# A change to a kernel

A Trainium2 kernel in Tile for eight cores. Each change is traced through the code before it is run; then its result is given, and at the end why.

## The inputs

From the reference program:

~~~python
kernel_name = 'mk_audio_tower_d2_tok_audfeat512_r4_1dc763'
~~~

The reference program's inputs, by name, type and shape, before any split over the cores:

~~~text
x: bfloat16 [64, 256, 64]
L0_tok_weight: bfloat16 [128, 192]
L0_tok_bias: bfloat16 [1, 128]
L0_attn_W_v: bfloat16 [128, 128]
L0_attn_W_theta: bfloat16 [128, 128]
L0_ffn_Wq: bfloat16 [1024, 128]
L0_ffn_bq: bfloat16 [1024]
L0_ffn_keys: bfloat16 [8, 2, 128, 64]
L0_ffn_w_down_embed: bfloat16 [16384, 128]
L0_ffn_w_up_embed: bfloat16 [16384, 128]
L1_attn_Wq: bfloat16 [128, 512]
L1_attn_Wk: bfloat16 [128, 512]
L1_attn_Wv: bfloat16 [128, 512]
L1_attn_Wo: bfloat16 [512, 128]
L1_attn_bo: bfloat16 [128]
L1_ffn_attn_w: bfloat16 [128, 1]
L1_ffn_attn_b: bfloat16 [1]
L1_ffn_gate_w: bfloat16 [128, 8]
L1_ffn_gate_b: bfloat16 [8]
L1_ffn_w1: bfloat16 [8, 128, 512]
L1_ffn_b1: bfloat16 [8, 512]
L1_ffn_w2: bfloat16 [8, 512, 128]
L1_ffn_b2: bfloat16 [8, 128]
~~~

## The kernel

This version passes the check below. Parts that the changes do not touch are left out, as marked.

~~~python
import numpy as np
import ml_dtypes
import concourse.bass as bass
import concourse.tile as tile
from concourse import mybir
BF = mybir.dt.bfloat16
F32 = mybir.dt.float32
I32 = mybir.dt.int32
U32 = mybir.dt.uint32
ALU = mybir.AluOpType
ACTF = mybir.ActivationFunctionType
AX = mybir.AxisListType
PSUM = bass.MemoryType.PSUM
DRAM = bass.MemoryType.DRAM
B, S, D = 8, 85, 128
N = B * S
HALF = 4 * S
CP, CH = 12, 8
DT = [(0, 106), (106, 106), (212, 106), (318, 108)]
GT = [(425, 128), (552, 128)]
DEND = 425
GXB = 108 * 128 * 2
GROUPS = [(5, 8), (0, 5)]
POSTS = [(5, 8), (2, 5), (0, 2)]
SETS = [(2, 8), (0, 2)]
GMAX = 5 * S
TX = 108
def input_shard_spec():
    return {"x": (("core_a", "core_b", "hbm"), None, None)}
class K:
    def __init__(self, tc, ins, outs):
        self.tc, self.nc, self.ins, self.outs = tc, tc.nc, ins, outs
    def const(self, arr, dt, name, back=False):
        nc = self.nc
        t = self.wt(list(arr.shape), dt, name) if back else self.wp.tile(list(arr.shape), dt, name=name)
        src = nc.inline_tensor(arr, name="c_" + name)
        eng = nc.sync if back else nc.scalar
        eng.dma_start(out=t[:], in_=src[tuple(slice(None) for _ in arr.shape)])
        return t
    def pin(self):
        self.nc.scalar.preload_act_table_set("natural_log_exp_and_others")
    def bankpair(self):
        return self.psX.tile([128, 2, 512], F32, name="px2")
    def bank(self, dt=F32):
        return self.psM.tile([128, 512 if dt == F32 else 1024], dt, name="pm")
    def sbank(self, dt=F32):
        return self.bank(dt) if self.side_m else self.bankc(dt)
    def scratch(self, dt=F32):
        return self.psY.tile([128, 512 if dt == F32 else 1024], dt, name="py")
    def bankc(self, dt=F32):
        return self.psC.tile([128, 512 if dt == F32 else 1024], dt, name="pc")
    def layernorm(self, h, out, lo, hi):
        nc = self.nc
        n = hi - lo
        hb = self.lp.tile([128, GMAX], BF, name="ln_hb")
# ... lines 56 to 60 left out
        xc = self.lp.tile([128, GMAX], F32, name="ln_xc")
        nc.vector.tensor_tensor(out=xc[:, 0:n], in0=h[:, lo:hi], in1=mp[:, 0:n], op=ALU.subtract)
        yield 1
        sq = self.lp.tile([128, GMAX], BF, name="ln_hb")
# ... lines 65 to 69 left out
        rs = self.lp.tile([128, GMAX], F32, name="ln_rs")
# ... lines 71 to 75 left out
    def run(self):
        tc, nc, ins = self.tc, self.nc, self.ins
        from contextlib import ExitStack
        with ExitStack() as es:
            P = lambda **k: es.enter_context(tc.tile_pool(**k))
            T = dict(reuse_waits="tile")
# ... lines 82 to 91 left out
            with ExitStack() as ds:
                D = lambda **k: ds.enter_context(tc.tile_pool(**k))
# ... lines 94 to 107 left out
            with tc.tile_pool(name="bw", bufs=1, **T) as self.bw, tc.tile_pool(name="bs", bufs=4, **T) as self.sp, tc.tile_pool(name="bs2", bufs=2, **T) as self.sq, ExitStack() as pst:
# ... lines 109 to 111 left out
    def bwt(self, shape, dt, name):
        return self.bw.tile(shape, dt, name=name)
    def wt(self, shape, dt, name):
        size = int(np.prod(shape[1:])) * (2 if dt == BF else 4)
        t = self.wa.tile(shape, dt, name=name, offset=self.wo)
        self.wo += (size + 31) // 32 * 32
        assert self.wo <= 32768
        return t
    def fa(self, shape, dt, name):
        size = int(np.prod(shape[1:])) * (2 if dt == BF else 4)
        t = self.ap.tile(shape, dt, name=name, offset=self.fo)
        self.fo += (size + 31) // 32 * 32
        assert self.fo <= GXB
        return t
    def at(self, shape, dt, name, off):
        return self.ap.tile(shape, dt, name=name, offset=off)
    def step(self):
        live = []
        for c in self.live:
            if next(c, None) is not None:
                live.append(c)
        self.live = live
        if self.gchunks and self.gpos <= self.clock and not self.live:
            self.start_chunk()
    def start_chunk(self):
        c = self.gather_chunk(*self.gchunks.pop(0))
        next(c)
        self.live.append(c)
        self.gpos += 7.8
    def flush(self, n):
        while self.gchunks and self.gchunks[0][0] < n:
            self.clock = max(self.clock, self.gpos)
            self.step()
        while self.live:
            self.step()
    def psum(self, stack, tag, x, m, c, y=0):
        for n, b in (("psX", x), ("psM", m), ("psC", c), ("psY", y)):
            if b:
                setattr(self, n, stack.enter_context(self.tc.tile_pool(name=n + tag, bufs=b, space=PSUM, reuse_waits="tile")))
    def setup(self):
# ... lines 152 to 165 left out
        self.onesd = wp.tile([128, 128], BF, name="onesd")
        nc.vector.memset(self.onesd[:], 1.0 / 128)
        self.ones = wp.tile([128, GMAX], BF, name="ones")
        nc.vector.memset(self.ones[:], 1.0)
        self.eps = wp.tile([128, 1], F32, name="eps")
# ... lines 171 to 177 left out
        self.codes = wp.tile([128, 128], I32, name="codes")
        nc.gpsimd.iota(self.codes[:], [[1, 128]], base=0, channel_multiplier=0)
        self.identf = self.const(np.eye(128).astype(np.float32), F32, "identf")
        self.wdn, self.wu = [], self.pw.tile([128, 128, 128], BF, name="wu")
# ... lines 182 to 189 left out
        self.awk = wp.tile([128, 512], BF, name="awk")
        self.xn1 = wp.tile([128, N], BF, name="xn1")
        self.ek0 = wp.tile([128, 4, 3 * S], BF, name="ek0")
        self.table = self.dp.tile([16384, 256], BF, name="table")
        self.iota = self.pw.tile([128, 128, CP], BF, name="iota")
        nc.gpsimd.iota(self.iota[:], [[1, 128], [0, CP]], base=0, channel_multiplier=0, allow_small_or_imprecise_dtypes=True)
    def load_back(self):
        nc, ins = self.nc, self.ins
        bf = ml_dtypes.bfloat16
        def row(name, n, src):
            t = self.wt([1, n], BF, name=name)
            nc.sync.dma_start(out=t[:], in_=src)
            return t
# ... lines 203 to 227 left out
        nc.sync.dma_start(out=self.w1[:], in_=ins["L1_ffn_w1"].rearrange("e d h -> d e h"))
        self.w2 = self.wt([128, 32, 128], BF, name="w2")
        nc.sync.dma_start(out=self.w2[:], in_=ins["L1_ffn_w2"].rearrange("e (c p) o -> p (e c) o", p=128))
        self.gbb = self.wt([128, 8], F32, "gbb")
        self.awb = self.wt([128, 128], BF, "awb")
        self.fabr = self.wt([1, 128], BF, "fabr")
        self.xn2 = self.wt([128, N], BF, "xn2")
        self.gates = self.wt([128, 8, 2], F32, "gates")
        self.pick = self.wt([128, 8, 2], U32, "pick")
    def back_weights(self):
        nc = self.nc
        pa = self.bank()
        nc.tensor.matmul(pa[:, 0:128], self.faw[:], self.ones[0:1, 0:128], start=True, stop=True)
        nc.vector.tensor_copy(out=self.awb[:], in_=pa[:, 0:128])
        nc.vector.tensor_copy(out=self.fabr[:], in_=self.fab[:].to_broadcast([1, 128]))
        nc.tensor.matmul(pa[:, 128:136], self.ones[0:1, 0:128], self.fgb[:], start=True, stop=True)
        nc.vector.tensor_copy(out=self.gbb[:], in_=pa[:, 128:136])
    def front_weights(self):
# ... lines 246 to 257 left out
        self.h = self.wp.tile([128, N], F32, name="h")
        self.q = self.wp.tile([128, N], BF, name="q")
# ... lines 260 to 262 left out
    def front(self, hf):
# ... lines 264 to 281 left out
        for _ in self.layernorm(h, xn, lo, hi):
# ... lines 283 to 297 left out
        for j in range(4):
# ... lines 299 to 301 left out
            nc.tensor.matmul(o, kv[:, j, :], xn[:, b * S:b * S + S], start=False, stop=True)
        nc.vector.tensor_tensor(out=h[:, lo:hi], in0=h[:, lo:hi], in1=po[:, 0:HALF], op=ALU.add)
        yield
        for _ in self.layernorm(h, q, lo, hi):
            yield
        yield
    def peer_weights(self):
# ... lines 309 to 318 left out
        M = self.pw.tile([128, 8, 2, 128], BF, name="M")
        bias = self.pw.tile([1, 8, 2, 128], BF, name="bias")
# ... lines 321 to 339 left out
    def build_tables(self):
        nc = self.nc
        tv = self.table[:, :].rearrange("(i j) (s d) -> i j s d", j=128, s=2)
        self.wdT = self.wa.tile([128, 128, 128], BF, name="wdT", offset=0)
        for c in range(8):
            js = slice(c * 16, c * 16 + 16)
            il = self.at([128, 16, 2, 128], BF, "il%d" % (c % 2), GXB + 32768 + 8192 * (c % 2))
            nc.gpsimd.tensor_copy(out=il[:, :, 0, :], in_=self.wdn[c][:])
            nc.gpsimd.tensor_copy(out=il[:, :, 1, :], in_=self.wu[:, js, :])
            nc.gpsimd.dma_start(out=tv[:, js, :, :], in_=il[:])
        nc.sync.dma_start(out=self.awk[:], in_=self.ins["L1_attn_Wk"][:, :])
    def wdt_unit(self, c):
        nc = self.nc
        pt = self.psX.tile([128, 2048], BF, name="px2")
        for j in range(16):
            nc.tensor.transpose(pt[:, j * 128:(j + 1) * 128], self.wdn[c][:, j, :], self.identb[:])
        dst, src = self.wdT[:, c * 16:c * 16 + 16, :], pt[:].rearrange("p (a b) -> p a b", b=128)
        if c % 2:
            nc.scalar.copy(dst, src)
        else:
            nc.vector.tensor_copy(out=dst, in_=src)
    def route(self, n0, T, ex):
        nc, sp = self.nc, self.sp
        Mf = self.M[:].rearrange("d h c e -> d (h c e)")
        bf = self.bias[:].rearrange("d h c e -> d (h c e)")
        v = sp.tile([128, 8, 2, 8], F32, name="v16")
        def scores(j):
            ps = self.scratch()
            nc.tensor.matmul(ps[0:T, :], self.q[:, n0:n0 + T], Mf[:, j * 512:(j + 1) * 512], start=True, stop=False)
            nc.tensor.matmul(ps[0:T, :], self.ones[0:1, 0:T], bf[:, j * 512:(j + 1) * 512], start=False, stop=True)
            return ps
        nxt = scores(0)
        for j in range(4):
            yield 1
            ps = nxt
            sc = sp.tile([128, 4, 128], I32, name="sc")
            nc.vector.scalar_tensor_tensor(out=sc[0:T], in0=ps[0:T, :].bitcast(I32).rearrange("p (a b) -> p a b", a=4), scalar=-128, in1=self.codes[0:T].unsqueeze(1).to_broadcast([T, 4, 128]), op0=ALU.bitwise_and, op1=ALU.bitwise_or)
            for g in range(4):
                nc.vector.max(out=v[0:T, j * 2 + g // 2, g % 2, :], in_=sc[0:T, g, :].bitcast(F32))
            if j < 3:
                nxt = scores(j + 1)
        yield 1
        c1 = sp.tile([128, 8, 8], I32, name="c1")
        c2 = sp.tile([128, 8, 8], I32, name="c2")
        nc.vector.tensor_scalar(out=c1[0:T], in0=v[0:T, :, 0, :].bitcast(I32), scalar1=127, scalar2=7, op0=ALU.bitwise_and, op1=ALU.logical_shift_left)
        nc.vector.tensor_scalar(out=c2[0:T], in0=v[0:T, :, 1, :].bitcast(I32), scalar1=127, scalar2=None, op0=ALU.bitwise_and)
        sm = sp.tile([128, 8, 20], F32, name="sm")
        cc = sp.tile([128, 8, 20], I32, name="cc")
        for (a0, na, nb, o) in ((0, 1, 8, 0), (1, 1, 4, 8), (2, 2, 2, 12), (4, 4, 1, 16)):
            shp = [T, 8, na, nb]
            def bc(ap_a, ap_b):
                return ap_a.unsqueeze(3).to_broadcast(shp), ap_b.unsqueeze(2).to_broadcast(shp)
            if na == 1:
                A = lambda t: t.to_broadcast([T, 8, nb])
                sa, sb = v[0:T, :, 0, a0:a0 + 1].to_broadcast([T, 8, nb]), v[0:T, :, 1, 0:nb]
                ca, cb = c1[0:T, :, a0:a0 + 1].to_broadcast([T, 8, nb]), c2[0:T, :, 0:nb]
                so, co = sm[0:T, :, o:o + nb], cc[0:T, :, o:o + nb]
            elif nb == 1:
                sa, sb = v[0:T, :, 0, a0:a0 + na], v[0:T, :, 1, 0:1].to_broadcast([T, 8, na])
                ca, cb = c1[0:T, :, a0:a0 + na], c2[0:T, :, 0:1].to_broadcast([T, 8, na])
                so, co = sm[0:T, :, o:o + na], cc[0:T, :, o:o + na]
            else:
                sa, sb = bc(v[0:T, :, 0, a0:a0 + na], v[0:T, :, 1, 0:nb])
                ca, cb = bc(c1[0:T, :, a0:a0 + na], c2[0:T, :, 0:nb])
                so = sm[0:T, :, o:o + 4].rearrange("p h (a b) -> p h a b", a=na)
                co = cc[0:T, :, o:o + 4].rearrange("p h (a b) -> p h a b", a=na)
            nc.vector.tensor_tensor(out=so, in0=sa, in1=sb, op=ALU.add)
            nc.vector.tensor_tensor(out=co, in0=ca, in1=cb, op=ALU.bitwise_or)
        nc.vector.scalar_tensor_tensor(out=sm[0:T].bitcast(I32), in0=sm[0:T].bitcast(I32), scalar=-16384, in1=cc[0:T], op0=ALU.bitwise_and, op1=ALU.bitwise_or)
        yield 1
        top = sp.tile([128, 8, 8], F32, name="top")
        for hh in range(8):
            nc.vector.max(out=top[0:T, hh, :], in_=sm[0:T, hh, :])
        code = self.ip.tile([128, 8, 8], I32, name="code%d" % n0)
        nc.vector.tensor_scalar(out=code[0:T], in0=top[0:T].bitcast(I32), scalar1=16383, scalar2=None, op0=ALU.bitwise_and)
        nc.vector.tensor_scalar(out=top[0:T].bitcast(I32), in0=top[0:T].bitcast(I32), scalar1=-16384, scalar2=8192, op0=ALU.bitwise_and, op1=ALU.bitwise_or)
        nc.vector.tensor_tensor(out=ex[0:T], in0=top[0:T], in1=top[0:T, :, 0:1].to_broadcast([T, 8, 8]), op=ALU.subtract)
        self.code = code
    def soft(self, name, n):
        nc = self.nc
        ex = self.ip.tile([128, n, 8, 8], F32, name="ex" + name)
        nc.gpsimd.memset(ex[:], 0.0)
        return ex
    def softmax(self, ex, n):
        nc = self.nc
        nc.scalar.activation(out=ex[:], in_=ex[:], func=ACTF.Exp)
        es = self.sp.tile([128, n, 8], F32, name="es%d" % n)
        nc.vector.tensor_reduce(out=es[:], in_=ex[:], axis=AX.X, op=ALU.add)
        nc.vector.reciprocal(out=es[:], in_=es[:])
        wt = self.sp.tile([128, n, 64], BF, name="wt%d" % n)
        nc.vector.tensor_tensor(out=wt[:].rearrange("p r (h k) -> p r h k", h=8), in0=ex[:], in1=es[:].unsqueeze(3).to_broadcast([128, n, 8, 8]), op=ALU.mult)
        return wt
    def gather_idx(self, n0, T, code):
        nc, sp = self.nc, self.sp
        P = T // 2
        cw = sp.tile([128, 64], F32, name="cw")
        nc.vector.tensor_copy(out=cw[0:T, :].rearrange("p (h k) -> p h k", h=8), in_=code[0:T])
        pt = self.scratch()
        nc.tensor.transpose(pt[0:64, 0:T], cw[0:T, :], self.identf[0:T, 0:T])
        idx = self.ip.tile([128, 64], U32, name="idx%d" % n0)
        pv = pt[0:64, 0:T].rearrange("p (a t) -> p a t", t=2)
        for t in range(2):
            nc.vector.tensor_copy(out=idx[t * 64:t * 64 + 64, 0:P], in_=pv[:, :, t])
        return idx
    def gather_wm(self, n0, T, wt, idx):
        nc, sp = self.nc, self.sp
        P = T // 2
        wm = self.ip.tile([128, 64, 2], BF, name="wm%d" % n0)
        nc.vector.memset(wm[:], 0.0)
        pt = self.scratch(BF)
        nc.tensor.transpose(pt[0:64, 0:T], wt[0:T, :], self.identb[0:T, 0:T])
        pv = pt[0:64, 0:T].rearrange("p (a t) -> p a t", t=2)
        for t in range(2):
            nc.vector.tensor_copy(out=wm[t * 64:t * 64 + 64, 0:P, t], in_=pv[:, :, t])
        skip = 1 if n0 == GT[1][0] else 0
        return [(n0 + 2 * c0, min(CH, P - c0), idx, wm, c0, skip if c0 == 0 else 0) for c0 in range(0, P, CH)]
    def gather_chunk(self, n0, n, idx, wm, c0, skip):
        nc = self.nc
        g = self.gp.tile([128, CH, 256], BF, name="g")
        for j in range(n):
            off = bass.IndirectOffsetOnAxis(ap=idx[:, c0 + j:c0 + j + 1], axis=0)
            if n0 == GT[0][0]:
                nc.gpsimd.indirect_dma_start(out=g[:, j, 0:128], out_offset=None, in_=self.ins["L0_ffn_w_down_embed"][:, :], in_offset=off)
                nc.gpsimd.indirect_dma_start(out=g[:, j, 128:256], out_offset=None, in_=self.ins["L0_ffn_w_up_embed"][:, :], in_offset=off)
            else:
                nc.gpsimd.indirect_dma_start(out=g[:, j, :], out_offset=None, in_=self.table[:, :], in_offset=off)
        pg = self.bank(BF)
        for j in range(n):
            nc.tensor.transpose(pg[:, j * 128:(j + 1) * 128], g[:, j, 0:128], self.identb[:])
        gt = self.gt2.tile([128, CH, 128], BF, name="gt")
# ... lines 470 to 473 left out
        for j in range(n):
            nc.tensor.matmul(px[:, 2 * j:2 * j + 2], gt[:, j, :], self.q[:, n0 + 2 * j:n0 + 2 * j + 2], start=True, stop=True)
        ge = self.gt2.tile([128, 2 * CH], BF, name="ge")
        if self.in_back:
            x = self.gt2.tile([128, 2 * CH], F32, name="gex")
            u = self.gt2.tile([128, 2 * CH], F32, name="geu")
            x, u = x[:, 0:2 * n], u[:, 0:2 * n]
            nc.vector.tensor_copy(out=x, in_=px)
            nc.vector.tensor_tensor(out=u, in0=x, in1=x, op=ALU.mult)
            nc.vector.tensor_scalar(out=u, in0=u, scalar1=0.044715, scalar2=1.0, op0=ALU.mult, op1=ALU.add)
            nc.vector.tensor_tensor(out=u, in0=u, in1=x, op=ALU.mult)
            nc.scalar.activation(out=u, in_=u, func=ACTF.Exp, scale=-2.0 * float(np.sqrt(2.0 / np.pi)))
            nc.vector.tensor_scalar(out=u, in0=u, scalar1=1.0, scalar2=None, op0=ALU.add)
            nc.vector.reciprocal(out=u, in_=u)
            nc.vector.tensor_tensor(out=ge[:, 0:2 * n], in0=u, in1=x, op=ALU.mult)
        else:
            nc.scalar.activation(out=ge[:, 0:2 * n], in_=px, func=ACTF.Gelu_apprx_tanh)
        yield 1
        V = self.gt2.tile([128, 2 * CH], BF, name="V")
        nc.vector.tensor_tensor(out=V[:, 0:2 * n], in0=ge[:, 0:2 * n], in1=wm[:, c0:c0 + n, :].rearrange("p a t -> p (a t)"), op=ALU.mult)
        yield 1
        for j in range(n):
            nc.tensor.matmul(po[:, 2 * j:2 * j + 2], g[:, j, 128:256], V[:, 2 * j:2 * j + 2], start=True, stop=True)
        hv = self.h[:, n0 + skip:n0 + 2 * n]
        nc.vector.tensor_tensor(out=hv, in0=hv, in1=po[:, skip:], op=ALU.add)
    def dense_ij(self, n0, T, code):
        nc, sp = self.nc, self.sp
        P = T // 2
        ij = sp.tile([128, 2, 64], I32, name="ij")
        cf = code[0:T].rearrange("p h k -> p (h k)")
        nc.vector.tensor_scalar(out=ij[0:T, 0, :], in0=cf, scalar1=7, scalar2=None, op0=ALU.logical_shift_right)
        nc.vector.tensor_scalar(out=ij[0:T, 1, :], in0=cf, scalar1=127, scalar2=None, op0=ALU.bitwise_and)
        cw = sp.tile([128, 2, 64], BF, name="cwb")
        nc.vector.tensor_copy(out=cw[0:T], in_=ij[0:T])
        pt = self.scratch(BF)
        nc.tensor.transpose(pt[:, 0:T], cw[0:T].rearrange("p a b -> p (a b)"), self.identb[0:T, 0:T])
        ijw = self.ip.tile([128, 3, 64], BF, name="ijw%d" % n0)
        for k in range(2):
            pv = pt[k * 64:k * 64 + 64, 0:T].rearrange("p (a t) -> p a t", t=2)
            for t in range(2):
                nc.vector.tensor_copy(out=ijw[t * 64:t * 64 + 64, k, 0:P], in_=pv[:, :, t])
        return ijw
    def dense_w(self, T, wt, ijw):
        nc = self.nc
        P = T // 2
        pt = self.scratch(BF)
        nc.tensor.transpose(pt[0:64, 0:T], wt[0:T, :], self.identb[0:T, 0:T])
        pv = pt[0:64, 0:T].rearrange("p (a t) -> p a t", t=2)
        for t in range(2):
            nc.vector.tensor_copy(out=ijw[t * 64:t * 64 + 64, 2, 0:P], in_=pv[:, :, t])
    def dense_x(self, n0, T, gx):
        nc = self.nc
        for j0 in range(0, 128, 4):
            ps = self.scratch()
            for j in range(4):
                nc.tensor.matmul(ps[:, j * T:(j + 1) * T], self.wdT[:, j0 + j, :], self.q[:, n0:n0 + T], start=True, stop=True)
            nc.scalar.activation(out=gx[:, 0:T, j0:j0 + 4].rearrange("p n j -> p j n"), in_=ps[:, 0:4 * T].rearrange("p (j n) -> p j n", n=T), func=ACTF.Gelu_apprx_tanh)
            yield 1
    def onehot(self, k, c0):
        nc = self.nc
        cn = min(CP, DT[k][1] // 2 - c0)
        u = self.nu % 2
        self.nu += 1
        A = self.at([128, 128, CP], BF, "ohA%d" % u, 2 * GXB + 3072 * u)
        Bm = self.at([128, 128, CP], BF, "ohB%d" % u, 2 * GXB + 6144 + 3072 * u)
        bc = lambda m: self.ijw[k][:, m, c0:c0 + cn].unsqueeze(1).to_broadcast([128, 128, cn])
        io = self.iota[:, :, 0:cn]
        self.AB = A, Bm
        nc.vector.tensor_tensor(out=A[:, :, 0:cn], in0=io, in1=bc(0), op=ALU.is_equal)
        yield
        nc.vector.tensor_tensor(out=A[:, :, 0:cn], in0=A[:, :, 0:cn], in1=bc(2), op=ALU.mult)
        yield
        nc.vector.tensor_tensor(out=Bm[:, :, 0:cn], in0=io, in1=bc(1), op=ALU.is_equal)
    def g_matmul(self, k, c0, g0, n, AB):
        A, Bm = AB
        pg = self.bankpair()
        for j in range(n):
            for t in range(2):
                pr = slice(t * 64, t * 64 + 64)
                self.nc.tensor.matmul(pg[:, t, j * 128:(j + 1) * 128], A[pr, :, g0 + j], Bm[pr, :, g0 + j], start=True, stop=True)
        return pg
    def g_evac(self, pg, n, direct):
        src = pg[:, :, 0:n * 128].rearrange("p t (j e) -> p j t e", e=128)
        if direct:
            return src
        self.ng = (self.ng + 1) % 3
        gs = self.at([128, 8, 128], BF, "gs%d" % self.ng, 2 * GXB + 12288 + 2048 * self.ng)
        self.nc.scalar.copy(gs[:, 0:2 * n, :].rearrange("p (j t) e -> p j t e", t=2), src)
        return gs[:, 0:2 * n, :]
    def g_apply(self, src, k, c0, g0, n, direct):
        r0 = 2 * (c0 + g0)
        gv = self.gx[k][:, r0:r0 + 2 * n, :]
        if direct:
            gv = gv.rearrange("p (j t) e -> p j t e", t=2)
        self.nc.vector.tensor_tensor(out=gv, in0=src, in1=gv, op=ALU.mult)
    def up(self, k):
        nc = self.nc
        n0, T = DT[k]
        po = self.bankc()
        for j in range(128):
            nc.tensor.matmul(po[:, 0:T], self.wu[:, j, :], self.gx[k][:, 0:T, j], start=(j == 0), stop=(j == 127))
            if j % 8 == 7:
                yield 1
        m = min(T, DEND - n0)
        nc.vector.tensor_tensor(out=self.h[:, n0:n0 + m], in0=self.h[:, n0:n0 + m], in1=po[:, 0:m], op=ALU.add)
    def late_routes(self):
        ex = self.soft("l", 3)
        yield from self.route(*GT[1], ex[:, 0])
        idx = self.gather_idx(*GT[1], self.code)
        yield 1
        for m in (2, 3):
            yield from self.route(*DT[m], ex[:, m - 1])
            self.ijw.append(self.dense_ij(*DT[m], self.code))
            yield 1
        wt = self.softmax(ex, 3)
        yield 1
        self.gchunks += self.gather_wm(*GT[1], wt[:, 0, :], idx)
        yield 1
        for m in (2, 3):
            self.dense_w(DT[m][1], wt[:, m - 1, :], self.ijw[m])
            yield 1
    def dense(self):
        nc, tc = self.nc, self.tc
        E = mybir.EngineType
        self.in_back = False
        self.gchunks, self.live = [], []
        self.clock = self.gpos = 0.0
        self.nu = self.ng = 0
        ex = self.soft("e", 3)
        ijw = self.ijw = []
        gx = self.gx = [None] * 4
        gx[0] = gx[2] = self.at([128, TX, 128], BF, "gx0", 0)
        xg = self.dense_x(*DT[0], gx[0])
        def xunits():
            for c in range(8):
                self.wdt_unit(c)
                yield
            for _ in xg:
                yield
        xu = xunits()
        with tc.manual_schedule(engines={E.PE}):
            for _ in self.route(*GT[0], ex[:, 2]):
                next(xu, None)
                next(xu, None)
            idx = self.gather_idx(*GT[0], self.code)
            for k in range(2):
                for _ in self.route(*DT[k], ex[:, k]):
                    for _ in range(3):
                        next(xu, None)
                ijw.append(self.dense_ij(*DT[k], self.code))
            wt = self.softmax(ex, 3)
            for k in range(2):
                self.dense_w(DT[k][1], wt[:, k, :], ijw[k])
            self.gchunks += self.gather_wm(*GT[0], wt[:, 2, :], idx)
            for _ in xu:
                pass
        gx[1] = gx[3] = self.at([128, TX, 128], BF, "gx1", GXB)
        late = self.late_routes()
        with tc.manual_schedule(engines={E.PE, E.Activation, E.DVE}):
            chunks = [(k, c0) for k, t in enumerate(DT) for c0 in range(0, t[1] // 2, CP)]
            for _ in self.onehot(*chunks[0]):
                pass
            AB = {chunks[0]: self.AB}
            groups = []
            for ci, (k, c0) in enumerate(chunks):
                cn = min(CP, DT[k][1] // 2 - c0)
                groups += [(ci, k, c0, g0, min(4, cn - g0)) for g0 in range(0, cn, 4)]
            per = [sum(1 for g in groups if g[1] == k) for k in range(len(DT))]
            oh, ohk, prev = None, None, None
            ups, x2, done, pos = [], self.dense_x(*DT[1], gx[1]), 0, 0
            m = 1
            pg = self.g_matmul(*groups[0][1:], AB[chunks[0]])
            for i, (ci, k, c0, g0, n) in enumerate(groups):
                if g0 == 0:
                    if oh is not None:
                        for _ in oh:
                            pass
                    oh = None
                    if ci + 1 < len(chunks):
                        oh, ohk = self.onehot(*chunks[ci + 1]), chunks[ci + 1]
                        next(oh)
                        AB[ohk] = self.AB
                src = self.g_evac(pg, n, False)
                if i + 1 < len(groups):
                    nx = groups[i + 1]
                    if nx[0] != ci and oh is not None:
                        for _ in oh:
                            pass
# ... lines 662 to 664 left out
                for _ in range(2 * m):
                    if x2 is not None:
                        next(x2, None)
                m = (16 * pos + per[k] - 1) // per[k] - done
                done += m
                if prev is not None:
                    self.g_apply(*prev)
                prev = (src, k, c0, g0, n, False)
                if oh is not None:
                    next(oh, None)
                for _ in range(m):
                    if ups and next(ups[0], None) is None:
                        ups.pop(0)
                if i + 1 == len(groups) or groups[i + 1][1] != k:
                    self.g_apply(*prev)
                    prev, done, pos, m = None, 0, 0, 0
                    for u in ups:
                        for _ in u:
                            pass
                    for _ in x2 or ():
                        pass
                    if k == len(DT) - 2:
                        self.load_back()
                    ups = [self.up(k)] if k + 1 < len(DT) else []
                    x2 = self.dense_x(*DT[k + 2], gx[k + 2]) if k + 2 < len(DT) else None
                if late is not None:
                    if next(late, None) is None:
                        late = None
                    self.clock += 1.0
                self.clock += 1.75
                self.step()
            self.flush(N)
            self.pin()
        self.in_back = True
    def back(self):
        (a0, a1), (b0, b1) = GROUPS
        eka, ekb = self.ek0, self.bw.tile([128, 4, GMAX], BF, name="ek1")
        ata, atb = [self.bw.tile([128, 4, GMAX], BF, name="at%d" % k) for k in range(2)]
        todo = [(b, a0, eka, ata) for b in range(a0, a1)]
        live, tick, stage = [], 0, 0
        up = self.up(len(DT) - 1)
        for _ in range(3):
            next(up)
        self.back_weights()
        for _ in self.attn_pre(a0, a1, eka):
            next(up, None)
        self.side_m = False
        def then():
            for _ in up:
                yield 1
            yield 1
            for i, _ in enumerate(self.attn_pre(b0, b1, ekb)):
                self.bready = i >= 7
                yield 1
        side = [then()]
        self.bready = self.tanh = False
        posts = [(p, ata if p[0] >= a0 else atb, a0 if p[0] >= a0 else b0) for p in POSTS]
        def sides():
            return [g for g in side if next(g, None) is not None]
        ndone = 0
        order = list(range(a0, a1)) + sorted(range(b0, b1), key=lambda b: (b < SETS[1][1], b))
        while True:
            if tick % 2 == 0 and todo:
                b, g0, ek, at = todo.pop(0)
                live.append([0, b, self.attn_seq(b * S, (b - g0) * S, ek, at)])
            for j, e in enumerate(sorted(live, key=lambda e: (1, 4, 6, 3, 5, 0, 2, 7).index(e[0]))):
                next(e[2])
                e[0] += 1
                if j == 1:
# ... lines 734 to 737 left out
            tick += 1
            if stage == 0 and self.bready:
                todo += [(b, b0, ekb, atb) for b in order[a1 - a0:]]
                stage = 1
            if stage == 1 and len(posts) > 1 and set(order[:ndone]) >= set(range(*posts[0][0])):
                side.append(self.attn_post(*posts.pop(0)))
            if stage == 1 and not todo and not live and len(posts) == 1:
                break
        self.side_m = True
        post = self.attn_post(*posts[0])
        self.tail(side, post)
    def tail(self, side, post):
        nc, sp = self.nc, self.sq
        flat = lambda t: t.rearrange("p a b -> p (a b)")
        regs = {}
        def load(b0, b1):
            _, r = nc.values_load_multi_w_load_instructions(
                self.pick[0:1, b0:b1, :].rearrange("a b k -> a (b k)"), engines=[mybir.EngineType.PE], min_val=0, max_val=7,
                skip_runtime_bounds_check_because="max_index over eight gate logits gives 0..7")
            for i, v in enumerate(r):
                regs[b0 + i // 2, i % 2] = v
        def first(b):
            ps = self.bankpair()
            xs = self.xn2[:, b * S:b * S + S]
            for k in range(2):
                r = regs[b, k]
                nc.tensor.matmul(ps[:, k, 0:4 * S], flat(self.bcat[0:4, bass.ds(r, 1), :]), self.blk[:], start=True, stop=False)
                for c in range(4):
                    nc.tensor.matmul(ps[:, k, c * S:c * S + S], flat(self.w1[:, bass.ds(r, 1), c * 128:c * 128 + 128]), xs, start=False, stop=(c == 3))
            return ps
        def hidden(ps):
            ht = sp.tile([128, 2, 4 * S], BF, name="ht")
            nc.scalar.activation(out=ht[:], in_=ps[:, :, 0:4 * S], func=ACTF.Gelu)
            return ht
        def second(b, ht):
            p2 = self.bank()
            for k in range(2):
                r = regs[b, k]
                o = p2[:, k * S:k * S + S]
                nc.tensor.matmul(o, flat(self.b2r[:, bass.ds(r, 1), :]), self.ones[0:1, 0:S], start=True, stop=False)
                for c in range(4):
                    w2 = self.w2[:].rearrange("p (e c) o -> p e c o", c=4)[:, :, c, :]
                    nc.tensor.matmul(o, flat(w2[:, bass.ds(r, 1), :]), ht[:, k, c * S:c * S + S], start=False, stop=(c == 3))
            eo = sp.tile([128, 2 * S], F32, name="eo")
            nc.scalar.activation(out=eo[:], in_=p2[:, 0:2 * S], func=ACTF.Gelu)
            hs = self.h[:, b * S:b * S + S]
            for k in range(2):
                nc.vector.scalar_tensor_tensor(out=hs, in0=eo[:, k * S:k * S + S], scalar=self.gates[:, b, k:k + 1], in1=hs, op0=ALU.mult, op1=ALU.add)
        seqs = [b for p in POSTS for b in range(*p)]
        starts = {p[0]: p for p in POSTS}
        load(*starts.pop(seqs[0]))
        ready = [first(seqs[0])]
        for i in range(10):
            next(post)
            side = [g for g in side if next(g, None) is not None]
            if i == 5:
                ready.append(first(seqs[1]))
        self.tanh = True
        side.append(post)
        def fill(n):
            for _ in range(n):
                side[:] = [g for g in side if next(g, None) is not None]
        hts = [hidden(ready[0])]
        for i, b in enumerate(seqs):
            if i + 1 < len(seqs):
                hts.append(hidden(ready[i + 1]))
            fill(2)
            second(b, hts[i])
            fill(2)
            if i + 2 < len(seqs):
                nb = seqs[i + 2]
                if nb in starts:
                    load(*starts.pop(nb))
                ready.append(first(nb))
            for lo, hi in SETS:
                if set(range(lo, hi)) <= set(seqs[:i + 1]) and b in range(lo, hi):
                    self.exchange(lo, hi)
    def attn_pre(self, b0, b1, ek):
        nc = self.nc
        lo, hi = b0 * S, b1 * S
        n = hi - lo
        yield from self.layernorm(self.h, self.xn1, lo, hi)
        yield 1
        for c in range(4):
            pk = self.sbank()
            nc.tensor.matmul(pk[:, 0:n], self.awk[:, c * 128:(c + 1) * 128], self.xn1[:, lo:hi], start=True, stop=True)
            nc.scalar.activation(out=ek[:, c, 0:n], in_=pk[:, 0:n], func=ACTF.Exp)
            yield 1
    def attn_post(self, p, at, off):
# ... lines 827 to 834 left out
        yield 1
        nc.vector.tensor_tensor(out=self.h[:, lo:hi], in0=po[:, 0:n], in1=self.h[:, lo:hi], op=ALU.add)
        yield from self.layernorm(self.h, self.xn2, lo, hi)
        yield 1
        yield from self.gate(b0, b1)
    def attn_seq(self, c0, l0, ek, at):
        nc, sp = self.nc, self.sp
# ... lines 842 to 846 left out
        va = sp.tile([S, 8, 65], BF, name="va")
# ... lines 848 to 850 left out
        qm = sp.tile([S, 8], F32, name="qm")
        yield 1
        nc.vector.tensor_reduce(out=qm[:], in_=pq, axis=AX.X, op=ALU.max)
        qs = sp.tile([S, 8, 64], F32, name="qs")
        nc.vector.tensor_tensor(out=qs[:], in0=pq, in1=qm[:].unsqueeze(2).to_broadcast([S, 8, 64]), op=ALU.subtract)
        qe = sp.tile([S, 8, 64], BF, name="qe")
        nc.scalar.activation(out=qe[:], in_=qs[:], func=ACTF.Exp)
        yield 1
        pt = self.bank(BF)
        for c in range(4):
            nc.tensor.transpose(pt[:, c * 86:c * 86 + S], qe[:, 2 * c:2 * c + 2, :].rearrange("p a b -> p (a b)"), self.identb[0:S, 0:S])
        qt = sp.tile([128, 4, S], BF, name="qt")
        nc.scalar.copy(qt[:], pt[:, 0:344].rearrange("p (c n) -> p c n", c=4)[:, :, 0:S])
        yield 1
        sT = sp.tile([S, 2, 4, S], BF, name="sT")
# ... lines 866 to 871 left out
        for a in range(2):
            nc.vector.tensor_tensor(out=sT[:, a], in0=pss[0:S, a, 0:4 * S].rearrange("m (c n) -> m c n", c=4), in1=self.mask[:].unsqueeze(1).to_broadcast([S, 4, S]), op=ALU.mult)
        yield 1
        pn = self.bankpair()
# ... lines 876 to 880 left out
        z = sp.tile([S, 2, 4], F32, name="qz")
        nc.vector.tensor_scalar(out=z[:], in0=pn[0:S, 0, 264:272].rearrange("p (g h) -> p g h", g=2), scalar1=8e-3, scalar2=None, op0=ALU.mult)
        nv = pn[0:S, :, 0:260].rearrange("p g (h e) -> p g h e", h=4)
        rr = sp.tile([S, 2, 4], F32, name="rr")
        nc.vector.tensor_tensor(out=rr[:], in0=nv[:, :, :, 64], in1=z[:], op=ALU.max)
        nc.vector.reciprocal(out=rr[:], in_=rr[:])
        ao = sp.tile([S, 8, 64], BF, name="ao")
        nc.vector.tensor_tensor(out=ao[:].rearrange("p (g h) e -> p g h e", g=2), in0=nv[:, :, :, 0:64], in1=rr[:].unsqueeze(3).to_broadcast([S, 2, 4, 64]), op=ALU.mult)
        yield 1
        pa = self.bank(BF)
# ... lines 891 to 894 left out
    def exp(self, out, in_, bias=None):
        nc = self.nc
        if not self.tanh:
            kw = {} if bias is None else dict(bias=bias)
            nc.scalar.activation(out=out, in_=in_, func=ACTF.Exp, **kw)
            return
        kw = {}
        if bias is not None:
            nc.vector.tensor_scalar(out=bias, in0=bias, scalar1=0.5, scalar2=None, op0=ALU.mult)
            kw = dict(bias=bias)
        nc.scalar.activation(out=out, in_=in_, func=ACTF.Tanh, scale=0.5, **kw)
        den = self.sq.tile([128, 128], F32, name="den")
        n = int(np.prod(out.shape[1:]))
        flat = out if len(out.shape) == 2 else out.rearrange("p a b -> p (a b)")
        d = den[0:out.shape[0], 0:n]
        nc.vector.tensor_scalar(out=d, in0=flat, scalar1=-1.0, scalar2=1.0, op0=ALU.mult, op1=ALU.add)
        nc.vector.reciprocal(out=d, in_=d)
        nc.vector.scalar_tensor_tensor(out=flat, in0=flat, scalar=1.0, in1=d, op0=ALU.add, op1=ALU.mult)
    def gate(self, b0, b1):
        nc, sp = self.nc, self.sq
        lo, hi = b0 * S, b1 * S
        n, nb = hi - lo, b1 - b0
        xn = self.xn2
        PB = 32 * nb
        ps = self.sbank()
        a = ps[0:PB, 0:S]
        gt = ps[0:S, 128:128 + 8 * nb].rearrange("p (b e) -> p b e", e=8)
        for b in range(nb):
            xb = xn[:, lo + b * S:lo + b * S + S]
            o = ps[32 * b:32 * b + 32, 0:S]
            nc.tensor.matmul(o, self.awb[:, 0:32], xb, start=True, stop=False, tile_position=(0, 32 * b))
            nc.tensor.matmul(o, self.fabr[:, 0:32], self.ones[0:1, 0:S], start=False, stop=True, tile_position=(0, 32 * b))
# ... lines 927 to 929 left out
        m = sp.tile([128, 1], F32, name="fm")
        nc.vector.tensor_reduce(out=m[0:PB], in_=a, axis=AX.X, op=ALU.max)
        nc.vector.tensor_scalar(out=m[0:PB], in0=m[0:PB], scalar1=-1.0, scalar2=None, op0=ALU.mult)
        ea = sp.tile([128, S], F32, name="fea")
        self.exp(ea[0:PB], a, m[0:PB])
        gs = sp.tile([S, 4, 9], F32, name="gsm")
# ... lines 936 to 941 left out
        aT = sp.tile([S, 4, 128], F32, name="faT")
        nc.vector.tensor_copy(out=aT[:, 0:nb], in_=pt[0:S, 0:PB].rearrange("p (b k) -> p b k", k=32)[:, :, 0:1].to_broadcast([S, nb, 128]))
        yield 1
        lgb = self.sbank()
# ... lines 946 to 949 left out
        z = sp.tile([128, 4], F32, name="fz")
        z = z[:, 0:nb]
        gl = sp.tile([128, 4, 8], F32, name="fgl")
        gl = gl[:, 0:nb]
        bc = lambda ap: ap.to_broadcast([128, nb, 8])
        nc.vector.reciprocal(out=z.unsqueeze(2), in_=lg[:, :, 8:9])
        nc.vector.tensor_tensor(out=gl, in0=lg[:, :, 0:8], in1=bc(z.unsqueeze(2)), op=ALU.mult)
        nc.vector.tensor_tensor(out=gl, in0=gl, in1=self.gbb[:].unsqueeze(1).to_broadcast([128, nb, 8]), op=ALU.add)
        t8 = sp.tile([128, 4, 8], F32, name="t8")
        for b in range(nb):
            nc.vector.max(out=t8[:, b, :], in_=gl[:, b, :])
        ge = sp.tile([128, 4, 8], F32, name="fge")
# ... lines 962 to 965 left out
        i8 = sp.tile([128, 4, 8], U32, name="i8")
# ... lines 967 to 970 left out
        z2 = sp.tile([128, 4], F32, name="fz2")
# ... lines 972 to 975 left out
        nc.vector.reciprocal(out=z, in_=z)
        nc.vector.tensor_tensor(out=self.gates[:, b0:b1, :], in0=ge[:, :, 0:2], in1=z.unsqueeze(2).to_broadcast([128, nb, 2]), op=ALU.mult)
        yield 1
    def exchange(self, b0, b1):
        nc, tc = self.nc, self.tc
        lo, hi = b0 * S, b1 * S
        n, f = hi - lo, b1 - b0
        hb = self.sq.tile([128, 6 * S], BF, name="hb")
        nc.vector.tensor_copy(out=hb[:, 0:n], in_=self.h[:, lo:hi])
        pt = self.bank(BF)
        hv = hb[:, 0:n].rearrange("d (p f) -> d f p", f=f)
        for j in range(f):
            nc.tensor.transpose(pt[0:S, j * 128:(j + 1) * 128], hv[:, j, :], self.identb[:])
        mine = self.bw.tile([128, f * 128], BF, name="mine%d" % b0)
        every = self.bwt([128, 8, f * 128], BF, "every%d" % b0)
        nc.gpsimd.memset(mine[64:128, :], 0.0)
        nc.scalar.copy(mine[0:S, :], pt[0:S, 0:f * 128])
        with tc.collective(replica_groups=[list(range(8))], shared_outs=[every[:]], sems=1) as cc:
            (recv,) = cc.sems
            cc.remote_dma_broadcast_einops(every[:], mine[:], remote_sem=recv, repeat="R p f -> S p R f")
            cc.wait_inc(recv, 16, acquire=[every[:]])
        ov = self.outs[0].rearrange("(r b) n d -> r (b n d)", r=8)[:, lo * 128:hi * 128].rearrange("r (p f) -> p r f", p=S)
        nc.sync.dma_start(out=ov, in_=every[0:S])
def kernel(tc, ins, outs):
    K(tc, ins, outs).run()
~~~

## The check

Each version is built for the chip and then run in the instruction-level simulator with its race detector on. The run must end, and the outputs must be finite and agree with the reference within bounds. A version can fail by a data race, a semaphore race, a deadlock, NaN or inf, wrong values, a read of memory that it has not written, or a refusal by the build. The simulator fills memory that was never written with NaN and refuses most reads of bytes that still belong to an earlier tile. Tile gives a tile its slot at its first write; tiles of one tag take their slots in the order in which the code first writes them, while other ready work may be reordered; a deadlock over slots is found when the kernel is built.

## Change 1, to the kernel above

~~~diff
--- before.py
+++ after.py
@@ -358,8 +358,9 @@
             nc.scalar.copy(dst, src)
         else:
             nc.vector.tensor_copy(out=dst, in_=src)
-    def route(self, n0, T, ex):
+    def route(self, n0, T):
         nc, sp = self.nc, self.sp
+        ex = sp.tile([128, 8, 8], F32, name="ex")
         Mf = self.M[:].rearrange("d h c e -> d (h c e)")
         bf = self.bias[:].rearrange("d h c e -> d (h c e)")
         v = sp.tile([128, 8, 2, 8], F32, name="v16")
@@ -414,20 +415,20 @@
         nc.vector.tensor_scalar(out=code[0:T], in0=top[0:T].bitcast(I32), scalar1=16383, scalar2=None, op0=ALU.bitwise_and)
         nc.vector.tensor_scalar(out=top[0:T].bitcast(I32), in0=top[0:T].bitcast(I32), scalar1=-16384, scalar2=8192, op0=ALU.bitwise_and, op1=ALU.bitwise_or)
         nc.vector.tensor_tensor(out=ex[0:T], in0=top[0:T], in1=top[0:T, :, 0:1].to_broadcast([T, 8, 8]), op=ALU.subtract)
-        self.code = code
-    def soft(self, name, n):
-        nc = self.nc
-        ex = self.ip.tile([128, n, 8, 8], F32, name="ex" + name)
-        nc.gpsimd.memset(ex[:], 0.0)
-        return ex
-    def softmax(self, ex, n):
-        nc = self.nc
-        nc.scalar.activation(out=ex[:], in_=ex[:], func=ACTF.Exp)
-        es = self.sp.tile([128, n, 8], F32, name="es%d" % n)
-        nc.vector.tensor_reduce(out=es[:], in_=ex[:], axis=AX.X, op=ALU.add)
-        nc.vector.reciprocal(out=es[:], in_=es[:])
-        wt = self.sp.tile([128, n, 64], BF, name="wt%d" % n)
-        nc.vector.tensor_tensor(out=wt[:].rearrange("p r (h k) -> p r h k", h=8), in0=ex[:], in1=es[:].unsqueeze(3).to_broadcast([128, n, 8, 8]), op=ALU.mult)
+        self.code, self.ex = code, ex
+    def softmax(self, ex, T):
+        nc, sp = self.nc, self.sp
+        ex = ex[0:T]
+        nc.scalar.activation(out=ex, in_=ex, func=ACTF.Tanh, scale=0.5)
+        den = sp.tile([128, 8, 8], F32, name="den")
+        nc.vector.tensor_scalar(out=den[0:T], in0=ex, scalar1=-1.0, scalar2=1.0, op0=ALU.mult, op1=ALU.add)
+        nc.vector.reciprocal(out=den[0:T], in_=den[0:T])
+        nc.vector.scalar_tensor_tensor(out=ex, in0=ex, scalar=1.0, in1=den[0:T], op0=ALU.add, op1=ALU.mult)
+        es = sp.tile([128, 8], F32, name="es")
+        nc.vector.tensor_reduce(out=es[0:T], in_=ex, axis=AX.X, op=ALU.add)
+        nc.vector.reciprocal(out=es[0:T], in_=es[0:T])
+        wt = sp.tile([128, 64], BF, name="wt")
+        nc.vector.tensor_tensor(out=wt[0:T].rearrange("p (h k) -> p h k", h=8), in0=ex, in1=es[0:T].unsqueeze(2).to_broadcast([T, 8, 8]), op=ALU.mult)
         return wt
     def gather_idx(self, n0, T, code):
         nc, sp = self.nc, self.sp
@@ -577,20 +578,20 @@
         m = min(T, DEND - n0)
         nc.vector.tensor_tensor(out=self.h[:, n0:n0 + m], in0=self.h[:, n0:n0 + m], in1=po[:, 0:m], op=ALU.add)
     def late_routes(self):
-        ex = self.soft("l", 3)
-        yield from self.route(*GT[1], ex[:, 0])
-        idx = self.gather_idx(*GT[1], self.code)
-        yield 1
-        for m in (2, 3):
-            yield from self.route(*DT[m], ex[:, m - 1])
-            self.ijw.append(self.dense_ij(*DT[m], self.code))
+        for kind, m in (("d", 1), ("g", 1), ("d", 2), ("d", 3)):
+            n0, T = (DT if kind == "d" else GT)[m]
+            yield from self.route(n0, T)
+            if kind == "d":
+                self.ijw.append(self.dense_ij(n0, T, self.code))
+            else:
+                idx = self.gather_idx(n0, T, self.code)
             yield 1
-        wt = self.softmax(ex, 3)
-        yield 1
-        self.gchunks += self.gather_wm(*GT[1], wt[:, 0, :], idx)
-        yield 1
-        for m in (2, 3):
-            self.dense_w(DT[m][1], wt[:, m - 1, :], self.ijw[m])
+            wt = self.softmax(self.ex, T)
+            yield 1
+            if kind == "d":
+                self.dense_w(T, wt, self.ijw[m])
+            else:
+                self.gchunks += self.gather_wm(n0, T, wt, idx)
             yield 1
     def dense(self):
         nc, tc = self.nc, self.tc
@@ -599,7 +600,6 @@
         self.gchunks, self.live = [], []
         self.clock = self.gpos = 0.0
         self.nu = self.ng = 0
-        ex = self.soft("e", 3)
         ijw = self.ijw = []
         gx = self.gx = [None] * 4
         gx[0] = gx[2] = self.at([128, TX, 128], BF, "gx0", 0)
@@ -612,19 +612,18 @@
                 yield
         xu = xunits()
         with tc.manual_schedule(engines={E.PE}):
-            for _ in self.route(*GT[0], ex[:, 2]):
-                next(xu, None)
-                next(xu, None)
+            for _ in self.route(*GT[0]):
+                for _ in range(3):
+                    next(xu, None)
             idx = self.gather_idx(*GT[0], self.code)
-            for k in range(2):
-                for _ in self.route(*DT[k], ex[:, k]):
-                    for _ in range(3):
-                        next(xu, None)
-                ijw.append(self.dense_ij(*DT[k], self.code))
-            wt = self.softmax(ex, 3)
-            for k in range(2):
-                self.dense_w(DT[k][1], wt[:, k, :], ijw[k])
-            self.gchunks += self.gather_wm(*GT[0], wt[:, 2, :], idx)
+            wt = self.softmax(self.ex, GT[0][1])
+            self.gchunks += self.gather_wm(*GT[0], wt, idx)
+            for _ in self.route(*DT[0]):
+                for _ in range(3):
+                    next(xu, None)
+            ijw.append(self.dense_ij(*DT[0], self.code))
+            wt = self.softmax(self.ex, DT[0][1])
+            self.dense_w(DT[0][1], wt, ijw[0])
             for _ in xu:
                 pass
         gx[1] = gx[3] = self.at([128, TX, 128], BF, "gx1", GXB)
@@ -764,7 +763,7 @@
                 nc.tensor.matmul(ps[:, k, 0:4 * S], flat(self.bcat[0:4, bass.ds(r, 1), :]), self.blk[:], start=True, stop=False)
                 for c in range(4):
                     nc.tensor.matmul(ps[:, k, c * S:c * S + S], flat(self.w1[:, bass.ds(r, 1), c * 128:c * 128 + 128]), xs, start=False, stop=(c == 3))
-            return ps
+                yield ps
         def hidden(ps):
             ht = sp.tile([128, 2, 4 * S], BF, name="ht")
             nc.scalar.activation(out=ht[:], in_=ps[:, :, 0:4 * S], func=ACTF.Gelu)
@@ -786,12 +785,16 @@
         seqs = [b for p in POSTS for b in range(*p)]
         starts = {p[0]: p for p in POSTS}
         load(*starts.pop(seqs[0]))
-        ready = [first(seqs[0])]
+        halves, ready = [], []
+        for b in seqs[0:2]:
+            halves += [first(b)] * 2
         for i in range(10):
             next(post)
             side = [g for g in side if next(g, None) is not None]
-            if i == 5:
-                ready.append(first(seqs[1]))
+            if i in (0, 2, 5, 9):
+                ps = next(halves.pop(0))
+                if i in (2, 9):
+                    ready.append(ps)
         self.tanh = True
         side.append(post)
         def fill(n):
@@ -808,7 +811,7 @@
                 nb = seqs[i + 2]
                 if nb in starts:
                     load(*starts.pop(nb))
-                ready.append(first(nb))
+                ready.append(list(first(nb))[1])
             for lo, hi in SETS:
                 if set(range(lo, hi)) <= set(seqs[:i + 1]) and b in range(lo, hi):
                     self.exchange(lo, hi)
~~~

### Trace

**Step 1. Hunks in order.**
- `route` drops its `ex` argument and takes `ex = sp.tile([128, 8, 8], F32, name="ex")`, a rotating tag. It stores `self.ex` beside `self.code`.
- `soft` (memset tiles in `ip`) is gone. `softmax` now handles one token tile on rows 0:T, with Tanh, tags `den`, `es` and `wt`.
- `late_routes` now does D1, G1, D2, D3, each with its own softmax and its own `dense_w` or `gather_wm`. It used to do G1, D2, D3 with one shared softmax.
- `dense` does G0 and D0 in the prelude. D1 moves out of the prelude into `late`.
- `first` in `tail` becomes a generator that yields `ps` after each k. It uses `psX` bank pairs and `regs`.
- `tail` steps two such generators at i = 0, 2, 5, 9. Later calls take `list(first(nb))[1]`.

**Step 2. Is the new softmax numerically equal?** The input is `top - top[:, :, 0:1]`, so it is at most 0. With t = tanh(x/2), `den` = 1 - t lies in [1, 2], and `(t + 1) * (1/den)` equals exp(x). At x = 0, t = 0 and the result is 1. At very negative x, t = -1 and the result is 0/2 = 0. There is no division by zero, and the row sum is at least 1. `reciprocal` is on VectorE, as the Trainium skill asks, and Tanh is on ScalarE. Absolute error near t = -1 touches only tiny weights. This closes on the line with `scalar1=-1.0, scalar2=1.0`.

**Step 3. Are rows T:128 read without the memset?** `ex = ex[0:T]`, `den[0:T]`, `es[0:T]` and `wt[0:T]` all restrict rows. The readers are `wt[0:T, :]` in `dense_w` and in `gather_wm`. `route` writes `ex[0:T]` in full before `softmax`. Shapes: `wt[0:T]` as [T, 8, 8], and `es` unsqueezed to [T, 8, 1] and broadcast. Nothing outside 0:T is read, so the removed memset is not needed.

**Step 4. Space and slots of the new tags.** Per slot, `ex` 256 B, `den` 256 B, `es` 32 B and `wt` 128 B come in; `es3` 96 B, `wt3` 384 B and two 768 B `ip` tiles go out. Growth is small. Each `ex` is consumed by the softmax that follows its own route before the next route begins, so the rotation has no crossing lifetimes. The dense pool definitions are left out (`run`), so no total is formed.

**Step 5. `first` as a generator.** `halves` holds [g0, g0, g1, g1]. At i = 0, g0 does k=0 (start to stop over its own bank of the pair). At i = 2 it does k=1 and is appended. At i = 5 and i = 9, g1 does the same. `regs` for both b come from `load(5, 8)`. `hidden(ready[0])` and `ready[1]` read both k halves, which are written by then. `list(first(nb))` yields two equal `ps`, and [1] exists. A generator abandoned after its second yield has no remaining work. Each k starts its own accumulation in a separate 512-column bank, so no start clears another's bits. This hunk closes.

**Step 6. Is D1 ready when the group loop first uses it?** Groups: T = 106 gives P = 53, chunks c0 = 0, 12, 24, 36, 48 with cn = 12, 12, 12, 12, 5. Groups of four: 3+3+3+3+2 = 14. So k=0 is i = 0..13, k=1 is i = 14..27, k=2 is i = 28..41.
`late` advances once per group, at the end of the iteration. One late item costs: `route` has four yields in `for j in range(4)`, one before `c1`, one before `top`, so six; then one after `dense_ij`, one after `softmax`, one after `dense_w`. That is nine calls.
D1 takes calls 1 to 9, so `dense_ij` is at i = 6 and `dense_w` at i = 8. The first use is `onehot(1, 0)`, created at the first group of k=0's last chunk, i = 12. D1 is complete by then.

**Step 7. Is D2 ready?** G1 takes calls 10 to 18 and D2 takes calls 19 to 27. Call n falls at i = n - 1. For D2, `self.ijw.append(...)` is call 25 (i = 24), `softmax` is call 26 (i = 25), and `dense_w` is call 27, at the end of i = 26.
The last chunk of k=1 (c0 = 48) has groups i = 26 and i = 27. At i = 26, g0 == 0, so `oh, ohk = self.onehot(*chunks[ci + 1])` is chunk (2, 0), and `next(oh)` emits the first compare on `bc(0)`. `ijw[2]` exists since i = 24, and planes 0 and 1 are written. No IndexError.
Later in the same iteration, after `g_apply`, comes `if oh is not None: next(oh, None)`. That emits `tensor_tensor(out=A..., in1=bc(2), op=ALU.mult)`, which reads `self.ijw[2][:, 2, 0:12]`. Only after it does the code reach `if late is not None: if next(late, None) is None`, which emits D2's `dense_w`.
So the read of plane 2 precedes in program order the only writes of plane 2, `ijw[t * 64:t * 64 + 64, 2, 0:P]`.

**Step 8. Could something else save it?** Lines 662 to 664 are left out; they sit between the draining of `oh` and the x2 loop, and no printed line there advances `late`. In the old order, D2's `dense_w` was call 24: G1 seven, D2 seven, D3 seven, softmax 22, gather 23, D2's weights 24, i = 23. That is three iterations before i = 26, so the old count was safe and the new one misses by one call.
Tile orders by program order: the later `dense_w` becomes a write after read. It cannot be moved before the multiply. VectorE is also manually scheduled here. `ijw212` has its own name, `dense_ij` writes only `k in range(2)`, and nothing memsets plane 2.

**Step 9. Consequence.** The multiply reads columns 0..11 of plane 2, bytes never written under that tile. They hold the NaN fill or the bytes of an earlier tile.

**Step 10. D3.** D3 takes calls 28 to 36, so `dense_w` is at i = 35, against i = 40 for `onehot(3, 0)`. This closes.

**Step 11. Weighing.** The one fault is D2's weight plane, read one late step too early. It is fixed by program order on every schedule. The forecast is a read of unwritten memory, with NaN as its other possible face.

Verdict before the run: it reads memory that it has not written, or goes out of bounds (chance of passing: 7 in 100).

### Result

The version read memory that it had not written, or went out of bounds.

~~~text
concourse.bass_interp.WorkerFailure: Worker process crashed during simulation: 1 (exit code 1), 2 (exit code 1), 3 (exit code 1), 4 (exit code 1), 5 (exit code 1), 6 (exit code 1), 7 (exit code 1), 8 (exit code 1)
Worker 1 raised RuntimeError: Attempt to read data for sbuf tensor ijw212_2511 (id: 242) accessed memory that's uninitialized
(The other workers' errors are in this exception's `raised`, and on stderr.)
~~~

## Trying a fix

Step 7 found it: worker 1's uninitialized `ijw212_2511` is D2's tile, whose plane 2 the multiply reads at i = 26, before late call 27 runs `dense_w`. The repair must emit that write earlier; merging `softmax` into the call of `dense_ij` makes every item eight calls.

~~~diff
--- before.py
+++ after.py
@@ -586,5 +586,4 @@
             else:
                 idx = self.gather_idx(n0, T, self.code)
-            yield 1
             wt = self.softmax(self.ex, T)
             yield 1
~~~

D1, G1, D2 and D3 now write their weights at calls 8, 16, 24 and 32. D2's `dense_w` falls at i = 23, before the read at i = 26; D3's falls at i = 31, before i = 40. No tile is added. The interleaving of `py` tiles shifts against `dense_x`, a small slot risk. The split `first` in `tail` was possibly not reached by the failed run, but its banks and registers look sound. Chance of passing: 87 in 100.

The patched version passed the check.

The run passes with D2's `dense_w` at call 24, which confirms that the order of the write and the multiply was the fault; the patched version was not run on a chip. The patch cures it by moving the write ahead. It gives up the late step between `dense_ij` or `gather_idx` and `softmax`, and `late` ends sooner, so `self.clock` gains fewer increments from it. The count shows no second place to mend. The split of `first` was not tested alone.

## Why change 1 failed

Tile keeps program order between a read and a write of the same bytes of a tile, so a read emitted before the only write of those bytes stays before it. The rule is Tile's; the order of the two lines comes from the code. Before the change D1 was done in the prelude, so `late` held only three seven-call items, the shared softmax and the weights, and D2's weights came at call 24, i = 23. The change puts D1 in front and makes every item nine calls long, so they come at call 27, i = 26. On a chip the multiply would use stale SBUF bytes as weights and give wrong results (not run).

The trace in hindsight. Step 7 decided it, and step 8's old count explains why the earlier order was safe. Steps 6 and 10 hold by the same count. Step 8 rests partly on the left-out lines 662 to 664 and named that; both runs are consistent with `late` not advancing there. Step 4's space question, left without a total, is answered as far as the check goes: the failing version built and ran to the read, and the patched version passed. Its "Growth is small" does not follow from its own figures: 672 B come in per slot and 2016 B go out, 1536 B of them in `ip`, so space grows only if `sp` has more than eight times the buffers of `ip`. Step 5's split of `first` is supported by that pass, as the patch does not touch it. Step 10's margin for D3 was not tested by itself, since the patched version issues D3's `dense_w` earlier, at i = 31.

To carry over. When a change adds items or yields to a generator that a loop steps at a fixed rate, recount the trip at which each product is issued against the trip that first reads it, down to the order inside that one iteration.
